# Bf16 DRAM copies of the FFN and output-projection weights for later reloads, DMA transposes for three more tiles of the last layer, and a merged store semaphore

A Trainium2 kernel in raw Bass for eight cores, reviewed for correctness before it was run.

## The reference

~~~python
import numpy as np
import jax
import jax.numpy as jnp
def _softmax(x, axis=-1):
    return jax.nn.softmax(x, axis=axis)
def _gelu(x):
    return jax.nn.gelu(x, approximate=True)
def _silu(x):
    return jax.nn.silu(x)
def _sigmoid(x):
    return jax.nn.sigmoid(x)
def _layernorm(x, axis=-1, eps=1e-5):
    m = jnp.mean(x, axis=axis, keepdims=True)
    v = jnp.var(x, axis=axis, keepdims=True)
    return (x - m) / jnp.sqrt(v + eps)
def _scatter_add(tgt, idx, src, axis=0):
    return tgt.at[idx].add(src)
def _segment_sum(src, seg, n):
    return jax.ops.segment_sum(src, seg, n)
kernel_name = 'mk_macaron_d1_jaxref_2048_daf3ff'
def setup_inputs(seed: int = 0):
    np.random.seed(seed)
    _w = jnp.asarray
    def _L0_attn_setup():
        import jax, jax.numpy as jnp
        import numpy as np
        HIDDEN = 2048
        NUM_HEADS = 16
        HEAD_DIM = 128
        BLOCK_SIZE = 64
        NUM_ACTIVE_BLOCKS = 4
        NEG_INF = -1e+30
        def _block_diagonal_additive_mask(seq_len: int) -> jnp.ndarray:
            bandwidth = NUM_ACTIVE_BLOCKS // 2
            bid = jnp.arange(seq_len) // BLOCK_SIZE
            active = jnp.abs(bid[:, None] - bid[None, :]) <= bandwidth
            return jnp.where(active, 0.0, NEG_INF).astype(jnp.float32)
        key = jax.random.key(seed)
        k0, k1, k2, k3, k4 = jax.random.split(key, 5)
        B, S = (2, 2048)
        scale = 1.0 / np.sqrt(HIDDEN)
        return {'hidden_states': jax.random.normal(k0, (B, S, HIDDEN), dtype=jnp.float32), 'Wq': jax.random.normal(k1, (HIDDEN, NUM_HEADS * HEAD_DIM), dtype=jnp.float32) * scale, 'Wk': jax.random.normal(k2, (HIDDEN, NUM_HEADS * HEAD_DIM), dtype=jnp.float32) * scale, 'Wv': jax.random.normal(k3, (HIDDEN, NUM_HEADS * HEAD_DIM), dtype=jnp.float32) * scale, 'Wo': jax.random.normal(k4, (NUM_HEADS * HEAD_DIM, HIDDEN), dtype=jnp.float32) * scale}
    _L0_attn_in = _L0_attn_setup()
    def _L0_ffn_setup():
        import jax, jax.numpy as jnp
        import numpy as np
        B, S, D, K, R = (4, 2048, 2048, 8, 64)
        key = jax.random.key(seed)
        ks = jax.random.split(key, 7)
        x = jax.random.normal(ks[0], (B, S, D), dtype=jnp.float32)
        U = jax.random.normal(ks[1], (K, D, R), dtype=jnp.float32) * 0.02
        V = jax.random.normal(ks[2], (K, R, D), dtype=jnp.float32) * 0.02
        W1 = jax.random.normal(ks[3], (D, D), dtype=jnp.float32) * 0.02
        b1 = jnp.zeros((D,), dtype=jnp.float32)
        W2 = jax.random.normal(ks[4], (D, K), dtype=jnp.float32) * 0.02
        b2 = jnp.zeros((K,), dtype=jnp.float32)
        return {'x': x, 'U': U, 'V': V, 'W1': W1, 'b1': b1, 'W2': W2, 'b2': b2}
    _L0_ffn_in = _L0_ffn_setup()
    _d = {
        "L0_attn_hidden_states": _L0_attn_in["hidden_states"],
        "L0_attn_Wq": _L0_attn_in["Wq"],
        "L0_attn_Wk": _L0_attn_in["Wk"],
        "L0_attn_Wv": _L0_attn_in["Wv"],
        "L0_attn_Wo": _L0_attn_in["Wo"],
        "L0_ffn_U": _L0_ffn_in["U"],
        "L0_ffn_V": _L0_ffn_in["V"],
        "L0_ffn_W1": _L0_ffn_in["W1"],
        "L0_ffn_b1": _L0_ffn_in["b1"],
        "L0_ffn_W2": _L0_ffn_in["W2"],
        "L0_ffn_b2": _L0_ffn_in["b2"],
    }
    _x0 = _d["L0_attn_hidden_states"]
    _d["L0_attn_hidden_states"] = jax.random.normal(jax.random.fold_in(jax.random.key(seed), 1), (4, 4096, 2048), dtype=_x0.dtype)
    del _x0
    return _d
def reference(L0_attn_hidden_states, L0_attn_Wq, L0_attn_Wk, L0_attn_Wv, L0_attn_Wo, L0_ffn_U, L0_ffn_V, L0_ffn_W1, L0_ffn_b1, L0_ffn_W2, L0_ffn_b2):
    def _L0_attn_ref(hidden_states, Wq, Wk, Wv, Wo):
        import jax, jax.numpy as jnp
        import numpy as np
        HIDDEN = 2048
        NUM_HEADS = 16
        HEAD_DIM = 128
        BLOCK_SIZE = 64
        NUM_ACTIVE_BLOCKS = 4
        NEG_INF = -1e+30
        def _block_diagonal_additive_mask(seq_len: int) -> jnp.ndarray:
            bandwidth = NUM_ACTIVE_BLOCKS // 2
            bid = jnp.arange(seq_len) // BLOCK_SIZE
            active = jnp.abs(bid[:, None] - bid[None, :]) <= bandwidth
            return jnp.where(active, 0.0, NEG_INF).astype(jnp.float32)
        B, S, _ = hidden_states.shape
        scaling = HEAD_DIM ** (-0.5)
        def split_heads(x):
            return x.reshape(B, S, NUM_HEADS, HEAD_DIM).transpose(0, 2, 1, 3)
        q = split_heads(hidden_states @ Wq)
        k = split_heads(hidden_states @ Wk)
        v = split_heads(hidden_states @ Wv)
        mask = _block_diagonal_additive_mask(S)
        scores = jnp.einsum('bhsd,bhtd->bhst', q, k) * scaling + mask[None, None]
        attn = jax.nn.softmax(scores.astype(jnp.float32), axis=-1).astype(q.dtype)
        out = jnp.einsum('bhst,bhtd->bhsd', attn, v)
        out = out.transpose(0, 2, 1, 3).reshape(B, S, NUM_HEADS * HEAD_DIM)
        return out @ Wo
    def _L0_ffn_ref(x, U, V, W1, b1, W2, b2):
        import jax, jax.numpy as jnp
        import numpy as np
        B, S, D, K, R = (4, 2048, 2048, 8, 64)
        h = jax.nn.relu(jnp.einsum('bsd,de->bse', x, W1) + b1)
        alpha = jax.nn.softmax(jnp.einsum('bse,ek->bsk', h, W2) + b2, axis=-1)
        vx = jnp.einsum('krd,bsd->bskr', V, x)
        uvx = jnp.einsum('kdr,bskr->bskd', U, vx)
        out = jnp.einsum('bsk,bskd->bsd', alpha, uvx)
        return out
    x = L0_attn_hidden_states
    x = x + 0.5 * _L0_ffn_ref(_layernorm(x, axis=-1), L0_ffn_U, L0_ffn_V, L0_ffn_W1, L0_ffn_b1, L0_ffn_W2, L0_ffn_b2)
    x = x + _L0_attn_ref(_layernorm(x, axis=-1), L0_attn_Wq, L0_attn_Wk, L0_attn_Wv, L0_attn_Wo)
    x = x + 0.5 * _L0_ffn_ref(_layernorm(x, axis=-1), L0_ffn_U, L0_ffn_V, L0_ffn_W1, L0_ffn_b1, L0_ffn_W2, L0_ffn_b2)
    return x
~~~

## The kernel before

This version passed the check below.

Parts that the change does not touch are left out, as marked.

~~~python
from collections import deque
from contextlib import ExitStack
import numpy as np
import ml_dtypes
import concourse.bass as bass
import concourse.mybir as mybir
from concourse.bass_utils import run_bass_kernel_spmd
F32 = mybir.dt.float32
BF16 = mybir.dt.bfloat16
AF = mybir.ActivationFunctionType
ALU = mybir.AluOpType
AX = mybir.AxisListType
BF = ml_dtypes.bfloat16
D = 2048
NT = 17
NQ = 16
NEG = -1.0e30
EPS = 1e-5
QSCALE = float(128 ** -0.5)
BLOCKS = [[(0, 1), (1, 2), (3, 2)], [(5, 2), (7, 1)], [(8, 3)], [(11, 3)], [(14, 3)]]
GROUPS = [(0, 3), (3, 2), (5, 3), (8, 3), (11, 3), (14, 3)]
QGROUPS = [(0, 3), (3, 2), (5, 3), (8, 3), (11, 3), (14, 2)]
NG = 6
GROUP_OF = {t: g for g, (a, n) in enumerate(GROUPS) for t in range(a, a + n)}
PAIRS = 8
ENGS = ("sync", "scalar", "vector", "tensor", "gpsimd")
# ... lines 27 to 31 left out
class Prog:
# ... lines 33 to 39 left out
    def stage(self, name):
        for eng, short in (("vector", "dve"), ("scalar", "act"), ("tensor", "pe"),
                           ("gpsimd", "pool")):
            self.done[eng] = self.new_sem(f"{short}_{name}")
    def wait(self, eng, *tokens):
        for tok in tokens:
            if tok is None:
                continue
# ... lines 48 to 50 left out
            self.waited[eng][id(sem)] = v
            self.queue[eng].append(("wait", sem, v))
    def op(self, eng, fn, *tokens):
        self.wait(eng, self.before.get(eng), *tokens)
        sem = self.done[eng]
        sem.n += 1
# ... lines 57 to 59 left out
    def mm(self, fn, last=False):
# ... lines 61 to 66 left out
        return (sem, sem.n)
    def dma(self, eng, sem, dst, src, *tokens):
        self.wait(eng, *tokens)
        sem.n += 16
        self.queue[eng].append(("op", lambda e: e.dma_start(dst, src), sem, 16))
        return (sem, sem.n)
    def dma_turn(self, sem, dst, src, *tokens):
        self.wait("sync", *tokens)
        sem.n += 16
        self.queue["sync"].append(("op", lambda e: e.dma_start_transpose(dst, src), sem, 16))
        return (sem, sem.n)
    def flush(self):
        with self.nc.Block() as blk:
            def body(lst):
                def run(e):
                    for kind, a, sem, v in lst:
                        if kind == "wait":
                            e.wait_ge(a.h, sem)
                        else:
                            ins = a(e)
                            if sem is not None:
                                ins.then_inc(sem.h, v)
                return run
            lists = {e: [(k, a, b, (c[0] if c else None)) for k, a, b, *c in self.queue[e]]
                     for e in ENGS}
            blk.sync(body(lists["sync"]))
            blk.scalar(body(lists["scalar"]))
            blk.vector(body(lists["vector"]))
            blk.tensor(body(lists["tensor"]))
            blk.gpsimd(body(lists["gpsimd"]))
class Pool:
    def __init__(self, buffers):
        self.free = deque((b, ()) for b in buffers)
    def take(self):
        return self.free.popleft()
    def give(self, b, *tokens):
        self.free.append((b, tokens))
class Banks:
    def __init__(self, handles):
# ... lines 106 to 112 left out
def build_nc():
    nc = bass.Bass("TRN2", target_bir_lowering=False)
    dx = nc.dram_tensor("x", [NT * 128, D], F32, kind="ExternalInput")
    dw1 = nc.dram_tensor("w1", [D, D], F32, kind="ExternalInput")
    dwq = nc.dram_tensor("wq", [PAIRS * 128, 4096], F32, kind="ExternalInput")
    dwk = nc.dram_tensor("wk", [PAIRS * 128, 4096], F32, kind="ExternalInput")
    dwv = nc.dram_tensor("wv", [PAIRS * 128, 4096], F32, kind="ExternalInput")
    dwo = nc.dram_tensor("wo", [4 * 128, 8192], F32, kind="ExternalInput")
    dvf = nc.dram_tensor("vflat", [128, 8192], F32, kind="ExternalInput")
    duf = nc.dram_tensor("uflat", [128, 8192], F32, kind="ExternalInput")
    dw2 = nc.dram_tensor("w2p", [128, 128], F32, kind="ExternalInput")
    db1 = nc.dram_tensor("b1t", [128, 16], F32, kind="ExternalInput")
    db2 = nc.dram_tensor("b2b", [128, 8], F32, kind="ExternalInput")
    didb = nc.dram_tensor("d_idb", [128, 128], BF16, kind="ExternalInput")
    dy = nc.dram_tensor("y", [NQ * 128, D], F32, kind="ExternalOutput")
    x1d = nc.dram_tensor("x1d", [NQ * 128, D], F32, kind="Internal")
    x2d = nc.dram_tensor("x2d", [NQ * 128, D], F32, kind="Internal")
    xn2d = nc.dram_tensor("xn2d", [NT * 128, D], BF16, kind="Internal")
    od = nc.dram_tensor("od", [NQ * 128, D], BF16, kind="Internal")
    ctx = ExitStack()
    base = (nc.sbuf_base + 31) // 32 * 32
    def at(name, off, cols, dt):
        return nc.alloc_sbuf_tensor_at(name, [128, cols], dt, offset=base + off)
    def psum(name, cols):
        return ctx.enter_context(nc.psum_tensor(name, [128, cols], F32))
    sems = {}
    def S(name):
        if name not in sems:
            sems[name] = Sem(ctx.enter_context(nc.semaphore(name)))
        return sems[name]
    p = Prog(nc, S)
    def view(t, off, *dims):
        if isinstance(t, bass.AP):
            off += t.offset
            t = t.tensor
        return bass.AP(t, off, [[t.ap().ap[0][0], 128], *[list(d) for d in dims]])
    W1a = [at(f"W1a{e}", 4096 * e, D, BF16) for e in range(16)]
    Va = at("Va", 65536, 8192, BF16)
    Ua = at("Ua", 81920, 8192, BF16)
    Xa = [at(f"Xa{s}", 98304 + 8192 * s, D, F32) for s in range(7)]
    xnTa = at("xnTa", 155648, 6 * D, BF16)
# ... lines 154 to 173 left out
    xslots = [139264, 49152, 57344, 98304, 106496, 114688, 65536, 90112]
    Xc = [at(f"Xc{i}", o, D, F32) for i, o in enumerate(xslots)]
    W1c = [at(f"W1c{s}", o, 8192, BF16) for s, o in enumerate((73728, 122880, 0, 16384))]
    Vc = at("Vc", 147456, 8192, BF16)
    Uc = at("Uc", 32768, 8192, BF16)
    xnTc = at("xnTc", 173056, 6 * D, BF16)
    xnc = [at(f"xnc{s}", 197632 + 4096 * s, D, BF16) for s in range(2)]
    hTc = [at(f"hTc{s}", 205824 + 768 * s, 384, BF16) for s in range(3)]
# ... lines 182 to 184 left out
    def tiny(name, cols, dt):
        size = cols * (4 if dt == F32 else 2)
        t = at(name, small[0], cols, dt)
        small[0] += (size + 31) // 32 * 32
# ... lines 189 to 200 left out
    R = [psum(f"R{i}", 512) for i in range(4)]
# ... lines 202 to 206 left out
    Sb = [pS, pX]
    def rows(dram, r):
        return dram[r * 128:(r + 1) * 128, :]
    p.stage("first")
    cst = {}
    for name, dst, src in (("idb", idb, didb), ("b1t", b1T, db1), ("b2b", B2b, db2)):
        cst[name] = p.dma("scalar", S("c_" + name), dst[:, :], src[:, :])
    cst["mhalf"] = p.op("vector", lambda e: e.memset(mhalf[:, :], -0.5))
    tbank = {"at": 0, "ended": [None, None]}
    def transposes(src_cols, n, tokens):
        b = tbank["at"]
        tbank["at"] = 1 - b
        p.wait("tensor", tbank["ended"][b], cst["idb"], *tokens)
        tok = None
        for j in range(n):
# ... lines 222 to 226 left out
    class Norm:
# ... lines 228 to 251 left out
        def apply_act(self, x, st_tok):
# ... lines 253 to 258 left out
            return b, tok
        def turn(self, b, tok, dst, place, tokens):
            for half in range(2):
                bank, done = transposes(
# ... lines 263 to 269 left out
            return end
        def turn_dma(self, sem, b, tok, dst, place, tokens):
            end = p.dma_turn(sem, view(dst, place * D, (128, 16), (1, 128)), b[:, :], tok, *tokens)
            self.xn.give(b, end)
            return end
    class Layer:
        def __init__(self, W1, W1tok, V, Vtok, U, Utok, xnT, hT, zt, zT, banks):
# ... lines 277 to 288 left out
            self.al = {}
        def w1(self, blk, i0, n, place, e, xtokens):
            i, bank, ended = self.banks.next()
            w = n * 128
            p.wait("tensor", self.W1tok[e], ended, *xtokens)
            slot, off = self.W1(e)
            for c in range(16):
# ... lines 296 to 309 left out
        def logits_of(self, blk, i0, n, e, h, relu):
            col = (blk % 2) * 40 + i0 * 8
            p.wait("tensor", relu, cst["w2p"], self.plg_ended)
            for t in range(n):
                tok = p.mm(lambda en, t=t: en.matmul(
# ... lines 315 to 337 left out
        def v(self, place):
            i, bank, ended = self.banks.next()
            p.wait("tensor", self.Vtok, ended)
            for c in range(16):
                o = place * D + c * 128
# ... lines 343 to 362 left out
        def u(self, zT, tok, x):
            for cg in range(4):
                i, bank, ended = self.banks.next()
                p.wait("tensor", self.Utok, tok, ended)
                for kc in range(4):
                    done = p.mm(lambda e, kc=kc, bank=bank, cg=cg: e.matmul(
# ... lines 369 to 376 left out
            return add
        def vu(self, blk, places, xs, added, hooks, filler=None):
            n = len(places)
            zT = {}
# ... lines 381 to 411 left out
    for e in range(16):
        W1atok.append(p.dma("gpsimd", S(f"w1a{e}"), W1a[e][:, :], rows(dw1, e)))
        if e == 0:
            cst["w2p"] = p.dma("gpsimd", S("c_w2p"), W2b[:, :], dw2[:, :])
    Vatok = p.dma("gpsimd", S("va"), Va[:, :], dvf[:, :])
    Uatok = p.dma("gpsimd", S("ua"), Ua[:, :], duf[:, :])
    for t in (5, 6):
        load_x(t, "sync", W1atok[14])
    first = Layer(lambda e: (W1a[e], 0), W1atok, Va, Vatok, Ua, Uatok, xnTa, hTa, zta, zTa, banks5)
    norm = Norm(Pool(xna))
    place = {t: t for t in range(5)}
# ... lines 423 to 426 left out
    x_add, x1_tok, x_last = {}, {}, {}
    ln2_b, xn2_tok = {}, {}
    pending = []
    def flush_ln():
# ... lines 431 to 438 left out
    def ln1_half(t):
        stat[t] = norm.shift(*norm.stats(xa(t), xa_tok[t], minus=True))
        flush_ln()
    def ln1_act(t):
        norm_b[t] = norm.apply_act(xa(t), stat[t])
    def ln1_turn(t):
        if t not in norm_b:
            flush_ln()
        free = [first.v_done[place[t]]] if t in before else []
        if t < 5 or t == 7:
            xnT_tok[t] = norm.turn(*norm_b[t], xnTa, place[t], free)
        else:
            xnT_tok[t] = norm.turn_dma(S(f"tx{place[t]}"), *norm_b[t], xnTa, place[t], free)
    def ln2(t, then=None):
        stat[t] = norm.stats(xa(t), x_add[t])
# ... lines 454 to 461 left out
    def ln2_store(t):
        if t not in ln2_b:
            flush_ln()
        b, tok = ln2_b[t]
        xn2_tok[t] = p.dma("sync", S(f"sxn{t % 5}"), rows(xn2d, t), b[:, :], tok)
        norm.xn.give(b, xn2_tok[t])
    def added_a(blk):
        t0 = BLOCKS[blk][0][0]
        def run(k, tok):
            t = t0 + k
            x_add[t] = tok
            if t < NQ:
                eng = "sync" if t < 14 else "gpsimd"
                x1_tok[t] = p.dma(eng, S(f"sx1{t % 7}_{eng}"), rows(x1d, t), xa(t)[:, :], tok)
        return run
    def tiles_a(blk):
        return range(BLOCKS[blk][0][0], BLOCKS[blk][-1][0] + BLOCKS[blk][-1][1])
    def w1a(blk, sub, e):
        t, n = BLOCKS[blk][sub]
        first.w1(blk, t - BLOCKS[blk][0][0], n, place[t], e, [xnT_tok[q] for q in range(t, t + n)])
    def call(f, *args):
        return lambda: f(*args)
    def vu_a(blk, hooks):
        ts = tiles_a(blk)
        filler = call(w1a, blk + 1, 0, 0) if blk + 1 < len(BLOCKS) else first_k
        first.vu(blk, [place[t] for t in ts], [xa(t) for t in ts], added_a(blk), hooks, filler)
    def at_hooks(pairs):
        hooks = {}
        for k, f in pairs:
            hooks.setdefault(k, []).append(f)
        return hooks
# ... lines 493 to 496 left out
            for f in hooks.pop(i, []):
                f()
        assert not hooks, hooks
    for t in range(3):
        ln1(t)
        flush_ln()
    ln1_turn(0)
    ln1(3)
    flush_ln()
    items = [(0, 0), (0, 1), (0, 2)]
    items += [(1, e) for e in range(3)] + [(s, e) for e in (3, 4) for s in (0, 1)]
    items += [(2, e) for e in range(5)]
    items += [(s, e) for e in range(5, 16) for s in range(3)]
    hooks = at_hooks([(1, call(ln1_turn, 1)), (1, call(ln1, 4)), (1, flush_ln), (2, call(ln1_turn, 2)),
                      (7, call(ln1_turn, 3)), (9, call(ln1_turn, 4)),
                      (36, call(ln1, 5)), (39, call(ln1, 6)), (41, flush_ln)])
    run_items(0, items, hooks)
    vu_a(0, at_hooks([(("v", 1), call(ln1_turn, 5)), (("v", 2), call(ln1_turn, 6))]))
    def ln2_load(t, new):
        ln2(t, call(load_x, new, "gpsimd"))
    for t in range(3):
        ln2_load(t, 7 + t)
    flush_ln()
    items = [(s, e) for s in (0, 1) for e in range(16)]
    hooks = at_hooks([
        (4, call(ln2_store, 0)), (7, call(ln2_store, 1)), (9, call(ln2_store, 2)),
        (9, call(ln1_half, 7)), (10, call(ln2_load, 3, 10)), (10, flush_ln),
        (11, call(ln1_act, 7)), (11, call(ln1_half, 8)), (13, call(ln1_turn, 7)),
        (13, call(ln2_load, 4, 11)), (13, flush_ln), (17, call(ln1_act, 8)),
        (18, call(ln2_store, 3)), (20, call(ln1_turn, 8)), (22, call(ln1_half, 9)),
        (23, call(ln2_store, 4)), (26, call(ln1_act, 9)), (27, call(ln1_half, 10)),
        (29, call(ln1_turn, 9)), (31, call(ln1_act, 10))])
    run_items(1, items, hooks)
    vu_a(1, at_hooks([(("v", 1), call(ln1_turn, 10))]))
    slab_tok = {}
    def load_slab(name, pr, part, *tokens):
        s = pr % 2
        dst, src = {"k": (wkS, dwk), "q": (wqS, dwq), "v": (wvS, dwv)}[name]
        a, b = (0, 4096) if part is None else (part * 512, part * 512 + 512)
        if pr == 1:
            tokens += x_last[{"k": 14, "q": 15, "v": 16}[name]]
        slab_tok[(name, pr)] = p.dma("gpsimd", S(f"w{name}{s}"), dst[s][:, a:b],
                                     rows(src, pr)[:, a:b], *tokens)
    xn2T_tok = {}
    def load_xn2T(t, *tokens):
        xn2T_tok[GROUP_OF[t]] = [p.dma_turn(
            S(f"lxn{GROUP_OF[t]}"), view(xn2T, t * D, (128, 16), (1, 128)), rows(xn2d, t),
            xn2_tok[t], *tokens)]
    def turn_xn2(t, *tokens):
        if t not in ln2_b:
            flush_ln()
        b, tok = ln2_b[t]
        end = p.dma_turn(S(f"tx{place[t]}"), view(xn2T, t * D, (128, 16), (1, 128)), b[:, :],
                         tok, *tokens)
        xn2T_tok.setdefault(GROUP_OF[t], []).append(end)
        norm.xn.give(b, end)
    kq_end = {}
    q_end = {}
    v_end = {}
    proj_done = {}
    banks3 = Banks(R[:3])
    def proj(kind, pr, g, k, banks=banks3):
        s = pr % 2
        a, n = GROUPS[g] if kind != "q" else QGROUPS[g]
        w = n * 128
        i, bank, ended = banks.next()
        p.wait("tensor", slab_tok[(kind, pr)], *xn2T_tok[g], ended)
        if kind == "v":
            t = a + k
            for c in range(16):
                o = t * D + c * 128
                tok = p.mm(lambda e, c=c, o=o: e.matmul(
# ... lines 569 to 573 left out
            v_end[(pr, g)] = end
        else:
            wS = wkS[s] if kind == "k" else wqS[s]
            for c in range(16):
                tok = p.mm(lambda e, c=c: e.matmul(
                    bank[:, 0:w], wS[:, c * 256 + k * 128: c * 256 + (k + 1) * 128],
                    view(xn2T, a * D + c * 128, (D, n), (1, 128)),
                    start=(c == 0), stop=(c == 15)), last=(c == 15))
            if kind == "k":
                o = k * NT * 128 + a * 128
                end = p.op("scalar", lambda e: e.copy(Kb[s][:, o:o + w], bank[:, 0:w]), tok,
                           *(x_last[13] if pr == 0 else xn2T_tok[4] + xn2T_tok[5]))
                kq_end[(pr, g)] = end
            else:
                o = k * NQ * 128 + a * 128
                if (pr, g) == (0, 0):
                    end = p.op("scalar", lambda e: e.activation(
                        Qb[s][:, o:o + w], bank[:, 0:w], AF.Copy, scale=QSCALE), tok)
                else:
                    end = p.op("vector", lambda e: e.tensor_scalar_mul(
                        Qb[s][:, o:o + w], bank[:, 0:w], QSCALE), tok)
                q_end[(pr, g)] = end
        banks.ended[i] = end
        proj_done[(pr, g)] = tok
    def first_k():
        for k in range(2):
            proj("k", 0, 0, k, banks5)
    for blk in range(2, len(BLOCKS)):
        prev = list(tiles_a(blk - 1))
        nxt = [t for t in range(tiles_a(blk)[-1] + 1, min(tiles_a(blk)[-1] + 4, NT))]
        last_blk = blk == len(BLOCKS) - 1
        def free_then(t):
            ln2(t, call(load_x, t + 7, "gpsimd") if t + 7 < NT else None)
        def slab_part(name, t, part, blk=blk, e=0):
            load_slab(name, 0, part, *x_last[t], first.w1_done[(blk, e - 1)])
        pairs = []
        for i, t in enumerate(prev):
            pairs.append(((0, 0, 3)[i], call(free_then, t)))
            if t < 11:
                pairs.append((3 + 2 * i, call(ln2_store, t)))
        for i, t in enumerate(nxt):
            pairs.append(((5, 7, 9)[i], call(ln1, t)))
            pairs.append((9 + 2 * i, call(ln1_turn, t)))
        pairs.append((5 if last_blk else 10, flush_ln))
        if blk == len(BLOCKS) - 2:
            pairs += [(8 + i, lambda i=i: slab_part("k", 10, i, e=8 + i)) for i in range(8)]
        if last_blk:
            pairs += [(3 + i, lambda i=i: slab_part("q", 11, i, e=3 + i)) for i in range(8)]
            pairs += [(8 + i, lambda i=i: slab_part("v", 12, i, e=8 + i)) for i in range(8)]
            pairs += [(t + 2, lambda t=t: load_xn2T(t, first.w1_done[(blk, t)]))
                      for t in range(9)]
        run_items(blk, [(0, e) for e in range(16)], at_hooks(pairs))
        vu_a(blk, {})
        if last_blk:
            for t in (9, 10):
                load_xn2T(t, first.w1_done[(blk, 15)])
            for t in (11, 12, 13):
                turn_xn2(t, first.w1_done[(blk, 15)])
    last_v = first.v_done[place[16]]
    p.stage("attention")
    ln2(14)
    ln2(15)
    flush_ln()
    events = {}
    slot = [0]
    S_ended = [[tbank["ended"][1 - tbank["at"]]], [banks5.ended[4], first.plg_ended]]
    O_ended = [banks5.ended[3]]
    banks3.ended = banks5.ended[:3]
    banks3.at = banks5.at % 3
    ost_store = [None] * 3
    ost_tok = {}
    pn_free = [None] * 3
    pt_read = [None] * 4
    for b in range(3):
        p.op("vector", lambda e, b=b: e.memset(Pn[b][:, :], 0.0))
    units = [0]
    last_unit = {}
    def unit(pr, t):
        s = pr % 2
        u = units[0]
        units[0] += 1
        b = u % 2
        j0 = 1 if t == 0 else 0
        c0 = j0 * 128
        w = 384 - c0
        g_k = GROUP_OF[t + 1]
        a = att[b]
        kept = {}
        def scores():
            bank = Sb[b]
            p.wait("tensor", *[kq_end[(pr, g)] for g in range(g_k + 1)], q_end[(pr, GROUP_OF[t])],
                   *S_ended[b])
            key = (t - 1) * 128 + c0
            for h in range(2):
                tok = p.mm(lambda e, h=h: e.matmul(
# ... lines 669 to 671 left out
                    start=True, stop=True), last=(h == 1))
            p.op("vector", lambda e: e.memset(
                bass.AP(bank, 320, [[1024, 64], [512, 2], [1, 64]]), NEG), tok)
            if j0 == 0:
                p.op("vector", lambda e: e.memset(
                    bass.AP(bank, 64 * 1024, [[1024, 64], [512, 2], [1, 64]]), NEG), tok)
            mx = p.op("vector", lambda e: e.reduce_max(
                a[:, 0:2], view(bank, c0, (512, 2), (1, w)), AX.X, negate=True), tok)
            for h in range(2):
                ex = p.op("scalar", lambda e, h=h: e.activation(
# ... lines 682 to 686 left out
        def weights():
            p.op("vector", lambda e: e.reciprocal(a[:, 4:6], a[:, 2:4]), kept["ex"])
            for h in range(2):
                kept["nm"] = p.op("vector", lambda e, h=h: e.tensor_scalar_mul(
                    Pn[u % 3][:, h * 384 + c0:(h + 1) * 384],
                    Praw[b][:, h * 384 + c0:(h + 1) * 384], a[:, 4 + h:5 + h]), pn_free[u % 3])
        def turn():
            d = u % 4
            kept["pt"] = pn_free[u % 3] = p.dma_turn(
                S(f"pt{d}"), view(PTs[d], 0, (128, 6), (1, 128)), Pn[u % 3][:, :], kept["nm"],
                pt_read[d])
        def values():
            p.wait("tensor", kept["pt"], O_ended[0], *[v_end[(pr, g)] for g in range(g_k + 1)])
            for h in range(2):
                for j in range(j0, 3):
                    o = (t - 1 + j) * 256 + h * 128
                    tok = p.mm(lambda e, h=h, j=j, o=o: e.matmul(
                        R[3][:, h * 128:(h + 1) * 128], Vb[s][:, o:o + 128],
                        PTs[u % 4][:, (h * 3 + j) * 128:(h * 3 + j + 1) * 128],
                        start=(j == j0), stop=(j == 2)), last=(h == 1 and j == 2))
            pt_read[u % 4] = tok
            last_unit[pr] = tok
            g = GROUP_OF[t]
            a, n = QGROUPS[g]
            o = (pr * NG + g) % 3
            O_ended[0] = p.op("vector", lambda e: e.tensor_copy(
                ost[o][:, (t - a) * 256:(t - a + 1) * 256], R[3][:, 0:256]), tok, ost_store[o])
            if t == a + n - 1:
                dst = bass.AP(od, a * 128 * D + 2 * pr * 128,
                              [[D, 128], [128 * D, n], [1, 256]])
                ost_store[o] = p.dma("sync", S(f"so{o}"), dst,
                                     view(ost[o], 0, (256, n), (1, 256)), O_ended[0])
                ost_tok.setdefault(g, []).append(ost_store[o])
        return scores, weights, turn, values
    def between():
        for f in events.pop(slot[0], []):
            f()
        slot[0] += 1
    def plan(k, f):
        events.setdefault(k, []).append(f)
    def start_unit(k, pr, t):
        scores, weights, turn, values = unit(pr, t)
        def weigh():
            weights()
            turn()
        plan(k + 7, values)
        plan(k + 1, weigh)
        plan(k, scores)
    ready_after = [(0, 2), (2, 4), (4, 7), (7, 10), (10, 13), (13, 16)]
    def next_units(pr, g, k):
        for i, t in enumerate(range(*ready_after[g])):
            start_unit(k + 2 * i, pr, t)
    wo_tok = [None] * 4
    def load_wo(cg, part, *tokens):
        a = part * 1024
        wo_tok[cg] = p.dma("gpsimd", S(f"wo{cg}"), Wo[cg][:, a:a + 1024],
                           rows(dwo, cg)[:, a:a + 1024], *tokens)
    x_ready = {}
    o_tok = {}
    o_ended = [None, None]
    wo_done = {}
    def load_x1(t, eng, *tokens):
        x_ready[t] = p.dma(eng, S(f"dxc{t % 8}_{eng}"), Xc[t % 8][:, :], rows(x1d, t), x1_tok[t], *tokens)
    def load_o(t, eng):
        g = GROUP_OF[t]
        place = (g % 2) * 3 + t - QGROUPS[g][0]
        o_tok[t] = p.dma(eng, S(f"lo{place}_{eng}"), Ob[:, place * D:(place + 1) * D], rows(od, t),
                         o_ended[g % 2], *ost_tok[g])
    def early_o(t):
        o_ended[0] = o_ended[1] = last_unit[PAIRS - 2]
        load_o(t, "gpsimd")
    parts_due = deque()
    for pr in range(PAIRS):
        assert not parts_due
        if pr < PAIRS - 1:
            parts_due.extend((q, pr + 1, i) for i in range(8) for q in "kqv")
        for g in range(NG):
            if pr == PAIRS - 1 and g in (0, 2, 3, 5):
                parts_due.extend(({0: 0, 2: 1, 3: 2, 5: 3}[g], i) for i in range(8))
            work = [("k", 0), ("k", 1), ("q", 0), ("q", 1)]
            work += [("v", k) for k in range(GROUPS[g][1])]
            for n, (kind, k) in enumerate(work):
                if (kind, pr, g) != ("k", 0, 0):
                    proj(kind, pr, g, k)
                if pr < PAIRS - 1 and g > 0 and n % 2 == 0:
                    for q in range(2 if n == 0 else 1):
                        if parts_due:
                            load_slab(*parts_due.popleft(), proj_done[(pr, g)])
                if pr == PAIRS - 1 and parts_due:
                    load_wo(*parts_due.popleft(), proj_done[(pr, g)])
                if pr == 0 and g == 0:
                    if n == 3:
                        ln2(16)
                        flush_ln()
                        turn_xn2(14, last_v)
                    if n == 5:
                        turn_xn2(15, last_v)
                    if n == 6:
                        turn_xn2(16, last_v)
                between()
            next_units(pr, g, slot[0])
            if pr == PAIRS - 1 and g == 1:
                for t in range(3):
                    plan(slot[0] + 9 + 3 * t, call(early_o, t))
                plan(slot[0] + 18, call(load_x1, 0, "gpsimd", proj_done[(PAIRS - 2, NG - 1)]))
            if pr == PAIRS - 1 and g == 2:
                for t in (3, 4):
                    plan(slot[0] + 14 + 3 * (t - 3), call(early_o, t))
    p.stage("output")
    end7 = proj_done[(PAIRS - 1, NG - 1)]
    load_x1(1, "sync", proj_done[(PAIRS - 1, 4)])
    for t in range(2, 7):
        load_x1(t, "sync", end7)
    x2_add = {}
    x2_tok = {}
    def wo_piece(t, cg):
        g = GROUP_OF[t]
        i, bank, ended = banks3.next()
        p.wait("tensor", wo_tok[cg], o_tok[t], ended)
        place = (g % 2) * 3 + t - QGROUPS[g][0]
        for h in range(16):
            o = place * D + h * 128
            tok = p.mm(lambda e, h=h, o=o: e.matmul(
                bank[:, :], Ob[:, o:o + 128], Wo[cg][:, h * 512:(h + 1) * 512],
                start=(h == 0), stop=(h == 15)), last=(h == 15))
        xs = Xc[t % 8][:, cg * 512:(cg + 1) * 512]
        x2_add[t] = p.op("vector", lambda e: e.tensor_add(xs, xs, bank[:, :]), tok, x_ready[t])
        banks3.ended[i] = x2_add[t]
        wo_done[cg] = o_ended[g % 2] = tok
    def store_x2(t):
        x2_tok[t] = p.dma("sync", S(f"sx2{t % 8}"), rows(x2d, t), Xc[t % 8][:, :], x2_add[t])
        load_x1(t + 8, "gpsimd", x2_tok[t])
    W1ctok = [None] * 16
    def load_w1c(s, *tokens):
        src = bass.AP(dw1, s * 512 * D, [[D, 128], [128 * D, 4], [1, D]])
        tok = p.dma("gpsimd", S(f"w1c{s}"), view(W1c[s], 0, (D, 4), (1, D)), src, *tokens)
        for e in range(4 * s, 4 * s + 4):
            W1ctok[e] = tok
    while parts_due:
        load_wo(*parts_due.popleft())
    for cg in range(4):
        for t in range(3):
            wo_piece(t, cg)
            between()
    while events:
        between()
    attn_end = [last_unit[PAIRS - 1], *[x for x in ost_store]]
    load_x1(7, "sync", *attn_end)
    load_w1c(0, *attn_end)
    for t in (5, 6, 7):
        load_o(t, "scalar")
    for t in range(3):
        store_x2(t)
    for t in range(3, 11):
        g = GROUP_OF[t]
        if t == QGROUPS[g][0] and g > 1:
            for q in range(QGROUPS[g + 1][0], sum(QGROUPS[g + 1])):
                load_o(q, "scalar")
        for cg in range(4):
            wo_piece(t, cg)
        if t < 8:
            store_x2(t)
    for t in (14, 15):
        load_o(t, "scalar")
    norm_c = Norm(Pool(xnc))
    tbank["ended"] = [S_ended[0][0]] * 2
    norm_c_b, xnTc_tok = {}, {}
    ORDER = [3, 4, 5, 0, 2, 1]
    place_c = {}
    for i, g in enumerate(ORDER):
        for k in range(QGROUPS[g][1]):
            place_c[QGROUPS[g][0] + k] = (i % 2) * 3 + k
    v_done_c = {}
    def ln3(t):
        x = Xc[slot_c[t]]
        st = norm_c.stats(x, x2_add[t])
        flush_ln()
        def apply():
            norm_c_b[t] = norm_c.apply(x, st)
        pending.append(apply)
    def ln3_turn(t):
        if t not in norm_c_b:
            flush_ln()
        free = [v_done_c.get(place_c[t])]
        if 8 <= t < 11:
            xnTc_tok[t] = norm_c.turn(*norm_c_b[t], xnTc, place_c[t], free)
        else:
            xnTc_tok[t] = norm_c.turn_dma(S(f"tc{place_c[t]}"), *norm_c_b[t], xnTc, place_c[t], free)
    slot_c = {t: t % 8 for t in range(8, NQ)}
    hooks = at_hooks([(0, call(ln3, 8)), (1, call(ln3, 9)), (3, call(ln3_turn, 8)),
                      (4, call(ln3, 10)), (6, call(ln3_turn, 9)), (8, call(ln3_turn, 10))])
    n = 0
    for cg in range(4):
        for t in range(11, NQ):
            wo_piece(t, cg)
            for f in hooks.pop(n, []):
                f()
            n += 1
        if cg < 3:
            load_w1c(cg + 1, wo_done[cg])
    Vctok = p.dma("gpsimd", S("vc"), Vc[:, :], dvf[:, :], *o_ended)
    Uctok = p.dma("gpsimd", S("uc"), Uc[:, :], duf[:, :], wo_done[3])
    p.stage("last")
    final = Layer(lambda e: (W1c[e // 4], (e % 4) * D), W1ctok, Vc, Vctok, Uc, Uctok,
                  xnTc, hTc, ztc, zTc, banks5)
    final.v_done = v_done_c
    banks5.ended = [*banks3.ended, O_ended[0], S_ended[1][0]]
    final.plg_ended = S_ended[1][0]
    y_tok = []
    successor = {8: 0, 9: 1, 10: 2, 11: 5, 12: 6, 13: 7, 14: 3, 15: 4}
    def qtiles(g):
        return range(QGROUPS[g][0], sum(QGROUPS[g]))
    def done_c(g):
        def run(k, tok):
            t = QGROUPS[g][0] + k
            s = slot_c[t]
            y = p.dma("sync", S(f"sy{s}"), rows(dy, t), Xc[s][:, :], tok)
            y_tok.append(y)
            if t in successor:
                q = successor[t]
                slot_c[q] = s
                x2_add[q] = p.dma("gpsimd", S(f"dxc{s}_gpsimd"), Xc[s][:, :], rows(x2d, q), x2_tok[q], y)
        return run
    def w1c(i, e):
        ts = list(qtiles(ORDER[i]))
        final.w1(i, 0, len(ts), place_c[ts[0]], e, [xnTc_tok[t] for t in ts])
    for i, g in enumerate(ORDER):
        ts = list(qtiles(g))
        nxt = list(qtiles(ORDER[i + 1])) if i + 1 < NG else []
        first_at = 1 if i < 2 else 5
        pairs = []
        for k, t in enumerate(nxt):
            pairs.append((first_at + 2 * k, call(ln3, t)))
            pairs.append((first_at + 3 + 2 * k + (len(ts) == 2) * (1 + k), call(ln3_turn, t)))
        hooks = at_hooks(pairs)
        for e in range(16):
            if i == 0 or e > 0:
                w1c(i, e)
            for f in hooks.pop(e, []):
                f()
        assert not hooks, hooks
        final.vu(i, [place_c[t] for t in ts], [Xc[slot_c[t]] for t in ts], done_c(g), {},
                 call(w1c, i + 1, 0) if i + 1 < NG else None)
    p.wait("sync", *y_tok)
    p.flush()
    ctx.close()
    return nc
def _host_inputs(L0_attn_hidden_states, L0_attn_Wq, L0_attn_Wk, L0_attn_Wv,
# ... lines 935 to 937 left out
    def by_columns(w, n):
        w = np.asarray(w, dtype=np.float32).reshape(-1, 128, w.shape[1] // n, n)
        return np.ascontiguousarray(w.transpose(2, 1, 0, 3)).reshape(w.shape[2] * 128, -1)
    w1 = by_columns(L0_ffn_W1, 128)
    wq = by_columns(L0_attn_Wq, 256)
    wk = by_columns(L0_attn_Wk, 256)
    wv = by_columns(L0_attn_Wv, 256)
    wo = by_columns(L0_attn_Wo, 512)
    U = np.asarray(L0_ffn_U, dtype=np.float32)
    V = np.asarray(L0_ffn_V, dtype=np.float32)
# ... lines 948 to 955 left out
    idb = np.eye(128, dtype=BF)
    shared = dict(w1=w1, wq=wq, wk=wk, wv=wv, wo=wo, vflat=vflat, uflat=uflat,
                  w2p=w2p, b1t=b1t, b2b=b2b, d_idb=idb)
    in_maps = []
    for core in range(8):
        b, half = core // 2, core % 2
        xc = x[b, 0:2176] if half == 0 else x[b, 1920:4096][::-1]
        m = dict(shared)
        m["x"] = np.ascontiguousarray(xc)
        in_maps.append(m)
    return in_maps
_NC_CACHE = {}
def kernel(**inputs):
# ... lines 969 to 974 left out
    for core in range(8):
        b, half = core // 2, core % 2
        part = res.results[core]["y"]
        y[b, half * 2048:(half + 1) * 2048] = part if half == 0 else part[::-1]
    return y
~~~

## The change

The first layer already holds W1, V and U as bf16 in SBUF, so the change stores them to internal DRAM tensors and reloads the last layer's weights from there at half the bytes. Wo is cast from fp32 to bf16 by DRAM-to-DRAM DMAs spread over the first seven head pairs, and the final pair loads it from that copy. Tokens kept in `copy_tok` order the copies before SBUF is reused and before the copies are read. Tiles 8 to 10 of the last layer now use the DMA transpose like the other tiles, and the y stores share the `sx2` semaphores with the x2 stores to save semaphores.

~~~diff
--- before.py
+++ after.py
@@ -127,8 +127,12 @@
     dy = nc.dram_tensor("y", [NQ * 128, D], F32, kind="ExternalOutput")
     x1d = nc.dram_tensor("x1d", [NQ * 128, D], F32, kind="Internal")
     x2d = nc.dram_tensor("x2d", [NQ * 128, D], F32, kind="Internal")
     xn2d = nc.dram_tensor("xn2d", [NT * 128, D], BF16, kind="Internal")
+    w1b = nc.dram_tensor("w1b", [D, D], BF16, kind="Internal")
+    vb = nc.dram_tensor("vb", [128, 8192], BF16, kind="Internal")
+    ub = nc.dram_tensor("ub", [128, 8192], BF16, kind="Internal")
+    wob = nc.dram_tensor("wob", [4 * 128, 8192], BF16, kind="Internal")
     od = nc.dram_tensor("od", [NQ * 128, D], BF16, kind="Internal")
     ctx = ExitStack()
     base = (nc.sbuf_base + 31) // 32 * 32
     def at(name, off, cols, dt):
@@ -511,8 +515,15 @@
                       (7, call(ln1_turn, 3)), (9, call(ln1_turn, 4)),
                       (36, call(ln1, 5)), (39, call(ln1, 6)), (41, flush_ln)])
     run_items(0, items, hooks)
     vu_a(0, at_hooks([(("v", 1), call(ln1_turn, 5)), (("v", 2), call(ln1_turn, 6))]))
+    copy_tok = {}
+    def copy_w1(e):
+        copy_tok["w1"] = p.dma("scalar", S("w1b"), rows(w1b, e), W1a[e][:, :], W1atok[e])
+    def copy_vu(i):
+        dst, src, tok = ((vb, Va, Vatok), (ub, Ua, Uatok))[i // 4]
+        a = (i % 4) * 2048
+        copy_tok["vu"] = p.dma("scalar", S("vub"), dst[:, a:a + 2048], src[:, a:a + 2048], tok)
     def ln2_load(t, new):
         ln2(t, call(load_x, new, "gpsimd"))
     for t in range(3):
         ln2_load(t, 7 + t)
@@ -524,9 +535,10 @@
         (11, call(ln1_act, 7)), (11, call(ln1_half, 8)), (13, call(ln1_turn, 7)),
         (13, call(ln2_load, 4, 11)), (13, flush_ln), (17, call(ln1_act, 8)),
         (18, call(ln2_store, 3)), (20, call(ln1_turn, 8)), (22, call(ln1_half, 9)),
         (23, call(ln2_store, 4)), (26, call(ln1_act, 9)), (27, call(ln1_half, 10)),
-        (29, call(ln1_turn, 9)), (31, call(ln1_act, 10))])
+        (29, call(ln1_turn, 9)), (31, call(ln1_act, 10))]
+        + [(3 + 4 * i - i // 7, call(copy_vu, i)) for i in range(8)])
     run_items(1, items, hooks)
     vu_a(1, at_hooks([(("v", 1), call(ln1_turn, 10))]))
     slab_tok = {}
     def load_slab(name, pr, part, *tokens):
@@ -540,15 +552,15 @@
     xn2T_tok = {}
     def load_xn2T(t, *tokens):
         xn2T_tok[GROUP_OF[t]] = [p.dma_turn(
             S(f"lxn{GROUP_OF[t]}"), view(xn2T, t * D, (128, 16), (1, 128)), rows(xn2d, t),
-            xn2_tok[t], *tokens)]
+            xn2_tok[t], *copy_tok.values(), *tokens)]
     def turn_xn2(t, *tokens):
         if t not in ln2_b:
             flush_ln()
         b, tok = ln2_b[t]
         end = p.dma_turn(S(f"tx{place[t]}"), view(xn2T, t * D, (128, 16), (1, 128)), b[:, :],
-                         tok, *tokens)
+                         tok, *copy_tok.values(), *tokens)
         xn2T_tok.setdefault(GROUP_OF[t], []).append(end)
         norm.xn.give(b, end)
     kq_end = {}
     q_end = {}
@@ -614,8 +626,10 @@
         for i, t in enumerate(nxt):
             pairs.append(((5, 7, 9)[i], call(ln1, t)))
             pairs.append((9 + 2 * i, call(ln1_turn, t)))
         pairs.append((5 if last_blk else 10, flush_ln))
+        if blk in (2, 3):
+            pairs += [(2 * i + 1, call(copy_w1, 8 * (blk - 2) + i)) for i in range(8)]
         if blk == len(BLOCKS) - 2:
             pairs += [(8 + i, lambda i=i: slab_part("k", 10, i, e=8 + i)) for i in range(8)]
         if last_blk:
             pairs += [(3 + i, lambda i=i: slab_part("q", 11, i, e=3 + i)) for i in range(8)]
@@ -643,8 +657,10 @@
     ost_store = [None] * 3
     ost_tok = {}
     pn_free = [None] * 3
     pt_read = [None] * 4
+    p.wait("vector", copy_tok["vu"])
+    p.wait("scalar", copy_tok["vu"])
     for b in range(3):
         p.op("vector", lambda e, b=b: e.memset(Pn[b][:, :], 0.0))
     units = [0]
     last_unit = {}
@@ -736,12 +752,17 @@
     def next_units(pr, g, k):
         for i, t in enumerate(range(*ready_after[g])):
             start_unit(k + 2 * i, pr, t)
     wo_tok = [None] * 4
+    wo_casts = deque((cg, part) for cg in range(4) for part in range(8))
+    def cast_wo(cg, part, *tokens):
+        a = part * 1024
+        copy_tok["wo"] = p.dma("gpsimd", S("wob"), rows(wob, cg)[:, a:a + 1024],
+                               rows(dwo, cg)[:, a:a + 1024], *tokens)
     def load_wo(cg, part, *tokens):
         a = part * 1024
         wo_tok[cg] = p.dma("gpsimd", S(f"wo{cg}"), Wo[cg][:, a:a + 1024],
-                           rows(dwo, cg)[:, a:a + 1024], *tokens)
+                           rows(wob, cg)[:, a:a + 1024], copy_tok["wo"], *tokens)
     x_ready = {}
     o_tok = {}
     o_ended = [None, None]
     wo_done = {}
@@ -771,8 +792,10 @@
                 if pr < PAIRS - 1 and g > 0 and n % 2 == 0:
                     for q in range(2 if n == 0 else 1):
                         if parts_due:
                             load_slab(*parts_due.popleft(), proj_done[(pr, g)])
+                if pr < PAIRS - 1 and g == 0 and n < 5 and wo_casts:
+                    cast_wo(*wo_casts.popleft(), proj_done[(pr, g)])
                 if pr == PAIRS - 1 and parts_due:
                     load_wo(*parts_due.popleft(), proj_done[(pr, g)])
                 if pr == 0 and g == 0:
                     if n == 3:
@@ -817,10 +840,11 @@
         x2_tok[t] = p.dma("sync", S(f"sx2{t % 8}"), rows(x2d, t), Xc[t % 8][:, :], x2_add[t])
         load_x1(t + 8, "gpsimd", x2_tok[t])
     W1ctok = [None] * 16
     def load_w1c(s, *tokens):
-        src = bass.AP(dw1, s * 512 * D, [[D, 128], [128 * D, 4], [1, D]])
-        tok = p.dma("gpsimd", S(f"w1c{s}"), view(W1c[s], 0, (D, 4), (1, D)), src, *tokens)
+        src = bass.AP(w1b, s * 512 * D, [[D, 128], [128 * D, 4], [1, D]])
+        tok = p.dma("gpsimd", S(f"w1c{s}"), view(W1c[s], 0, (D, 4), (1, D)), src, copy_tok["w1"],
+                    *tokens)
         for e in range(4 * s, 4 * s + 4):
             W1ctok[e] = tok
     while parts_due:
         load_wo(*parts_due.popleft())
@@ -867,12 +891,9 @@
     def ln3_turn(t):
         if t not in norm_c_b:
             flush_ln()
         free = [v_done_c.get(place_c[t])]
-        if 8 <= t < 11:
-            xnTc_tok[t] = norm_c.turn(*norm_c_b[t], xnTc, place_c[t], free)
-        else:
-            xnTc_tok[t] = norm_c.turn_dma(S(f"tc{place_c[t]}"), *norm_c_b[t], xnTc, place_c[t], free)
+        xnTc_tok[t] = norm_c.turn_dma(S(f"tc{place_c[t]}"), *norm_c_b[t], xnTc, place_c[t], free)
     slot_c = {t: t % 8 for t in range(8, NQ)}
     hooks = at_hooks([(0, call(ln3, 8)), (1, call(ln3, 9)), (3, call(ln3_turn, 8)),
                       (4, call(ln3, 10)), (6, call(ln3_turn, 9)), (8, call(ln3_turn, 10))])
     n = 0
@@ -883,10 +904,10 @@
                 f()
             n += 1
         if cg < 3:
             load_w1c(cg + 1, wo_done[cg])
-    Vctok = p.dma("gpsimd", S("vc"), Vc[:, :], dvf[:, :], *o_ended)
-    Uctok = p.dma("gpsimd", S("uc"), Uc[:, :], duf[:, :], wo_done[3])
+    Vctok = p.dma("gpsimd", S("vc"), Vc[:, :], vb[:, :], copy_tok["vu"], *o_ended)
+    Uctok = p.dma("gpsimd", S("uc"), Uc[:, :], ub[:, :], copy_tok["vu"], wo_done[3])
     p.stage("last")
     final = Layer(lambda e: (W1c[e // 4], (e % 4) * D), W1ctok, Vc, Vctok, Uc, Uctok,
                   xnTc, hTc, ztc, zTc, banks5)
     final.v_done = v_done_c
@@ -899,9 +920,9 @@
     def done_c(g):
         def run(k, tok):
             t = QGROUPS[g][0] + k
             s = slot_c[t]
-            y = p.dma("sync", S(f"sy{s}"), rows(dy, t), Xc[s][:, :], tok)
+            y = p.dma("sync", S(f"sx2{s}"), rows(dy, t), Xc[s][:, :], tok)
             y_tok.append(y)
             if t in successor:
                 q = successor[t]
                 slot_c[q] = s
~~~

## The check

The check is the build for the chip, then a run in the instruction-level simulator with its race detector on. The run must end, and the outputs must be finite and agree with the reference within bounds. The ways it can end:

A. it passes
B. a data race: two accesses to the same memory (SBUF, PSUM or DRAM) that nothing orders, a PSUM bank conflict among them
C. a semaphore race: a wait that different increments can meet, or an increment or clear that is not ordered with a wait and can change what the wait sees
D. deadlock or hang: instructions wait on each other for ever, whether the build finds the cycle, the simulator stops, or the run times out
E. NaN or inf turns up in an output or on the way
F. wrong values: finite, but they differ from the reference by more than the check allows
G. a read of memory that was never written or still holds another tile's data, or an access out of bounds
H. the build refuses the kernel: no space, an operand or instruction that the hardware rules do not allow, or a check of the builder such as low-precision accumulation
I. the chip stops the program with an error

## The review, before the run

**Copies out of W1a, Va and Ua.** The eight `copy_vu` calls run in block 1 and take `vub` to 128. The sixteen `copy_w1` calls run in blocks 2 and 3 and take `w1b` to 256. Their hook slots (3 to 30 of 32 items, 1 to 15 of 16) all exist. Nothing waits on either semaphore before its last copy has been traced, so each wait needs every increment.

**Reuse of those bytes.** `xn2T` tiles 0 to 15 appear to lie over W1a and tile 16 over the start of Va. `load_xn2T` and `turn_xn2` wait on `*copy_tok.values()`. Vector and scalar wait on `vu` before attention writes begin. The PT transposes run on sync, which has already waited. The early `first_k` eviction writes Kb[0], which is gated by `x_last[13]`, an Xa slot. Safe.

**DRAM reads after writes.** `load_w1c` waits for `w1b` 256, and Vc and Uc wait for `vub` 128. There are 7 × 5 = 35 cast places for 32 casts, so every `load_wo` in the last pair waits for `wob` 512. Layouts match the fp32 sources, and every column is written. The casts are on gpsimd, the queue that may cast. Safe.

**`sx2{s}` for y.** Gpsimd waited for 16 in `load_x1(t + 8, "gpsimd", x2_tok[t])`. The y store that raises the count to 32 needs that loaded tile. The store that raises it to 48 follows a load that waited on `y`. The increments form a chain, and eight semaphores go while three arrive. Safe.

**`ln3_turn` through DMA.** The write to xnTc follows the norm token, which follows `x2_add[8]` and so all attention matmuls. Sync itself waited on `attn_end`. `tc0` to `tc2` are reused only after `v_done_c`. The two-buffer xnc pool never runs empty: 8 is given back before 10 is taken. Safe.

**Deadlock.** Every wait names an operation traced earlier, and each queue keeps trace order, so no cycle appears.

**`wob`, the place that deserves the least trust.** `copy_tok` also receives `"wo"`, and `turn_xn2` spreads all its values. In pair 0, group 0, `cast_wo` runs at n = 0 to 4. At n = 3 the fourth cast has been traced, so `turn_xn2(14, last_v)` makes sync wait for `wob` ≥ 64.

At n = 4 the fifth cast goes out on gpsimd. It waits only for `proj_done[(0, 0)]`, a tensor token. Nothing makes it wait for the fourth cast to land or for sync to pass its wait. Each cast adds 16, so casts 1, 2, 3 and 5 also make 64, as do partial counts from the DMA engines.

The Trainium skill's page "DMA: Bandwidth & Descriptors" says that DMAs in flight on one semaphore can fill each other's count, and that one queue does not order their completion. The transpose does not need Wo, so no value would be wrong, but the wait is ambiguous.

The later waits are sound. Tiles 15 and 16 wait for 80. Cast 6 needs `proj_done[(1, 0)]`, which follows the group-5 projections, and those wait for the transposes.

The older code avoids this shape: W1a has one semaphore per row block, multi-part loads wait on the last part, and reused store semaphores such as `so{o}` are chained through buffer reuse. Only a detector that treats one queue's completions as ordered would let this through.

**Numerics.** The same fp32-to-bf16 cast happens once and the bf16 reload is exact. The DMA transpose moves bf16 unchanged.

Chances: A 27%, B 6%, C 58%, D 2%, E 1%, F 1%, G 1%, H 3%, I 1%.

Forecast: C

## The result

The version failed with a semaphore race.

~~~text
SemaphoreRace: Pool (I-21373) increments semaphore 177:wob from 64 to 80 and is not ordered after SP (I-325)'s wait for it >= 64, which can be met by Pool (I-21363) (incremented it to 16), Pool (I-21364) (incremented it to 32), Pool (I-21366) (incremented it to 48), Pool (I-21368) (incremented it to 64) and also by Pool (I-21364) (incremented it to 32), Pool (I-21366) (incremented it to 48), Pool (I-21368) (incremented it to 64) and this update: on hardware the wait may pass after either.
~~~

## The repair

A later version passed the same check. Against the failing version:

~~~diff
--- before.py
+++ after.py
@@ -547,25 +547,25 @@
         a, b = (0, 4096) if part is None else (part * 512, part * 512 + 512)
         if pr == 1:
             tokens += x_last[{"k": 14, "q": 15, "v": 16}[name]]
         slab_tok[(name, pr)] = p.dma("gpsimd", S(f"w{name}{s}"), dst[s][:, a:b],
                                      rows(src, pr)[:, a:b], *tokens)
     xn2T_tok = {}
     def load_xn2T(t, *tokens):
         xn2T_tok[GROUP_OF[t]] = [p.dma_turn(
             S(f"lxn{GROUP_OF[t]}"), view(xn2T, t * D, (128, 16), (1, 128)), rows(xn2d, t),
-            xn2_tok[t], *copy_tok.values(), *tokens)]
+            xn2_tok[t], copy_tok["w1"], copy_tok["vu"], *tokens)]
     def turn_xn2(t, *tokens):
         if t not in ln2_b:
             flush_ln()
         b, tok = ln2_b[t]
         end = p.dma_turn(S(f"tx{place[t]}"), view(xn2T, t * D, (128, 16), (1, 128)), b[:, :],
-                         tok, *copy_tok.values(), *tokens)
+                         tok, copy_tok["w1"], copy_tok["vu"], *tokens)
         xn2T_tok.setdefault(GROUP_OF[t], []).append(end)
         norm.xn.give(b, end)
     kq_end = {}
     q_end = {}
     v_end = {}
     proj_done = {}
     banks3 = Banks(R[:3])
     def proj(kind, pr, g, k, banks=banks3):
         s = pr % 2
~~~

## Which parts matter

Each of these was run through the same check:

- only the part of the repair at lines 556 to 556 (from `xn2_tok[t], *copy_tok.values(), *tokens)]`) of the failing version: failed with a semaphore race, as before
- only the part of the repair at lines 562 to 562 (from `tok, *copy_tok.values(), *tokens)`) of the failing version: passed the check

## Why

`copy_tok` first receives two entries, `"vu"` and `"w1"`. Both hold their full counts when the transposes into `xn2T` wait on them, because all eight `copy_vu` calls and all sixteen `copy_w1` calls are traced in blocks 1 to 3. The third entry, `copy_tok["wo"]`, is written by `cast_wo` and moves forward with every cast. All the casts share `S("wob")`, which each one raises by 16.

In the failing version `turn_xn2` waits on `tok, *copy_tok.values(), *tokens`, so it takes whatever `"wo"` token exists when it is called. The calls for tiles 11, 12 and 13 come before any cast, so they pick up only `"vu"` and `"w1"`. The call for tile 14 comes later.

In pair 0, group 0, `cast_wo(*wo_casts.popleft(), proj_done[(pr, g)])` runs for `n < 5`, and it stands before the `if n == 3:` branch of the same trip. By n = 3 four casts have been traced, so the token is 64. `turn_xn2(14, last_v)` therefore puts a wait for `wob` >= 64 on sync.

At n = 4 the fifth cast is queued on gpsimd. Its token is `proj_done[(0, 0)]`, which comes from the tensor engine. That projection needs group 0 of `xn2T`, which sync loaded earlier, and not the transpose of tile 14. Nothing makes the fifth cast start after sync has passed its wait.

Five DMAs of 16 can then be in flight against a wait for 64, and four completions out of the five satisfy it. The message says this: Pool I-21373 takes `wob` "from 64 to 80" and "is not ordered after SP (I-325)'s wait for it >= 64". It gives two ways to meet the wait: casts 1 to 4, or casts 2 to 4 plus this update.

The wait for 80 at tile 15 covers all the casts then traced. The sixth cast belongs to pair 1 and waits for `proj_done[(1, 0)]`. That follows the group 5 projections of pair 0, which wait for the transposes of tiles 14 to 16. Only the fifth cast is loose.

The repair replaces the spread by `copy_tok["w1"], copy_tok["vu"]` in both helpers. The runs separate the two edits. The edit in `turn_xn2` alone passed. The edit in `load_xn2T` alone failed as before. The code agrees: `load_xn2T` is called only inside the block loop, before the first `cast_wo`, so its spread never contained `"wo"`. That edit has no effect on this fault and only guards against a later move of the call.

This is a cure and not a silencing. The transposes appear to overwrite SBUF bytes of W1 and V (the layout of `xn2T` is left out), so they need those copies to have finished, and both of those tokens remain. The transposes read and write neither `dwo` nor `wob`, so the removed wait protected nothing.

The real consumer, `load_wo`, keeps `copy_tok["wo"]`. There are 35 cast places for 32 casts in the first seven pairs, so its wait is for 512, which needs every cast.

Making the fifth cast wait for the transpose of tile 14 should also satisfy the checker (not run), but it would keep a dependence that no data requires.

## On a chip

By the code, this instance would do no harm: if the wait passed with one cast still in flight, the transpose that follows touches neither `dwo` nor `wob`, and `load_wo` later waits for the full 512. The ambiguity itself is real on hardware, since the Trainium skill's page "DMA: Bandwidth & Descriptors" states that two DMAs in flight on one semaphore can fill each other's count. No chip run is shown.

## The review in hindsight

The forecast was right, and the review named the exact lines. The step that decided it was to follow the dictionary and not its name: "`copy_tok` also receives `"wo"`, and `turn_xn2` spreads all its values." It then counted trips to the value: "At n = 3 the fourth cast has been traced, so `turn_xn2(14, last_v)` makes sync wait for `wob` ≥ 64." Last, it asked what the fifth cast waits for and found only a tensor token.

It also checked the neighbouring waits, and the sixth cast's chain through the group 5 projections holds. Its example of a second way to reach 64, casts 1, 2, 3 and 5, differs from the tool's, which leaves out the first cast. The argument is the same.

The 27% left for a pass rested on a detector that takes one queue's completions as ordered. The review itself cited the page that denies such an order.

## What to carry to other kernels

When a wait takes every token in a shared dictionary, list which keys exist at each call, in the order the code is traced; a key added later for another purpose becomes a wait there too. For each wait on a semaphore that many DMAs raise, compare its value with the increments that can be in flight. If one more DMA can start before the wait has passed, and nothing makes it wait for the counted ones to land, the count does not say which of them finished. Check that each token in the wait is one that the operation needs, and, on a semaphore that DMAs raise, that its value counts every increment that can have started before the wait passes, except those that wait for the counted ones to land.
